# A change to a kernel

A Trainium2 kernel in raw Bass. Each change is traced through the code before it is run; then its result is given, and at the end why.

## The inputs

From the reference program:

~~~python
kernel_name = 'mk_conv_seq_d1_conv_nchw256_fca91c'
_drawn_inputs = setup_inputs
def setup_inputs(seed: int = 0):
    np.random.seed(seed)
    _w = jnp.asarray
    def _rec_inputs():
        import jax
        import jax.numpy as jnp
        _gk = jax.random.key(seed)
        x = -0.0002091 + 1 * jax.random.normal(jax.random.fold_in(_gk, 1), (32, 256, 56, 56), jnp.float32)
        return x
    x = _rec_inputs()
    def _L0_conv_setup():
        import jax, jax.numpy as jnp
        import numpy as np
        N, C, H, W = (32, 256, 56, 56)
        COUT = 256
        E = 4
        D = 64
        EPS = 1e-05
        def _batchnorm(x, scale, bias):
            m = jnp.mean(x, axis=(0, 2, 3), keepdims=True)
            v = jnp.var(x, axis=(0, 2, 3), keepdims=True)
            xn = (x - m) * jax.lax.rsqrt(v + EPS)
            return xn * scale[None, :, None, None] + bias[None, :, None, None]
        key = jax.random.key(seed)
        ks = jax.random.split(key, 8)
        x = jax.random.normal(ks[0], (N, C, H, W), dtype=jnp.float32)
        dw_w = jax.random.normal(ks[1], (C, 1, 3, 3), dtype=jnp.float32) * 0.1
        bn1_scale = jnp.ones((C,), jnp.float32)
        bn1_bias = jnp.zeros((C,), jnp.float32)
        proj_w = jax.random.normal(ks[2], (D, C), dtype=jnp.float32) * 0.05
        proj_b = jnp.zeros((D,), jnp.float32)
        prototypes = jax.random.normal(ks[3], (E, D), dtype=jnp.float32) * 0.02
        gamma = jnp.array(1.0, jnp.float32)
        expert_w = jax.random.normal(ks[4], (E, COUT, C), dtype=jnp.float32) * 0.05
        bn2_scale = jnp.ones((COUT,), jnp.float32)
        bn2_bias = jnp.zeros((COUT,), jnp.float32)
        return {'x': x, 'dw_w': dw_w, 'bn1_scale': bn1_scale, 'bn1_bias': bn1_bias, 'proj_w': proj_w, 'proj_b': proj_b, 'prototypes': prototypes, 'gamma': gamma, 'expert_w': expert_w, 'bn2_scale': bn2_scale, 'bn2_bias': bn2_bias}
    _L0_conv_all = _L0_conv_setup()
    _L0_conv_in = {k: v for k, v in _L0_conv_all.items() if k in ('dw_w', 'bn1_scale', 'bn1_bias', 'proj_w', 'proj_b', 'prototypes', 'gamma', 'expert_w', 'bn2_scale', 'bn2_bias', )}
    del _L0_conv_all
    return {
        "x": x,
        "L0_conv_dw_w": _L0_conv_in["dw_w"],
        "L0_conv_bn1_scale": _L0_conv_in["bn1_scale"],
        "L0_conv_bn1_bias": _L0_conv_in["bn1_bias"],
        "L0_conv_proj_w": _L0_conv_in["proj_w"],
        "L0_conv_proj_b": _L0_conv_in["proj_b"],
        "L0_conv_prototypes": _L0_conv_in["prototypes"],
        "L0_conv_gamma": _L0_conv_in["gamma"],
        "L0_conv_expert_w": _L0_conv_in["expert_w"],
        "L0_conv_bn2_scale": _L0_conv_in["bn2_scale"],
        "L0_conv_bn2_bias": _L0_conv_in["bn2_bias"],
    }
def setup_inputs(seed=0):
    import zlib
    import numpy as np
    out = dict(_drawn_inputs(seed))
    spreads = {'L0_conv_bn1_scale': (1.0, 0.2),
     'L0_conv_bn1_bias': (0.0, 0.1),
     'L0_conv_proj_b': (0.0, 0.676),
     'L0_conv_bn2_scale': (1.0, 0.2),
     'L0_conv_bn2_bias': (0.0, 0.1)}
    factors = {}
    for name, (base, spread) in spreads.items():
        noise = np.random.default_rng([zlib.crc32(name.encode()), seed]).standard_normal(out[name].shape)
        drawn = base * np.exp(spread * noise) if base else spread * noise
        out[name] = jnp.asarray(drawn.astype(out[name].dtype))
    for name, factor in factors.items():
        out[name] = (out[name] * factor).astype(out[name].dtype)
    return out
~~~

## The kernel

This version passes the check below. Parts that the changes do not touch are left out, as marked.

~~~python
from contextlib import ExitStack
import concourse.bass as bass
from concourse import mybir
fp32 = mybir.dt.float32
f32r = mybir.dt.float32r
ALU = mybir.AluOpType
ACT = mybir.ActivationFunctionType
AX = mybir.AxisListType
N, C, H, W = 32, 256, 56, 56
E, D, COUT = 4, 64, 256
EPS = 1e-5
P = 128
G = C // P
HW = H * W
PIX = N * HW
IMAGES = 2
BLOCKS0 = P // 32
QUARTER = HW // 4
Q_ROWS = H // 4
SUB_ROWS = Q_ROWS // 2
ROWS = 8
# ... lines 22 to 29 stand in the diff
TILES = 4
CH = TILES * P
CHUNKS = PIX // CH
# ... lines 33 to 40 stand in the diff
    if isinstance(value, int) and value <= 0:
        return
    engine.wait_ge(sem, value)
def exists(unit):
    return not isinstance(unit, int) or unit >= 0
def build(nc, x, dw, bn1s, bn1b, projT, projb, proto, protoT, gamma, expT, bn2s, bn2b, out):
    conv = nc.dram_tensor("conv_scratch", (G, P, PIX), fp32, kind="Internal").ap()
    mixd = nc.dram_tensor("mixed_scratch", (G, P, PIX), fp32, kind="Internal").ap()
    x_units = x.rearrange("n (g p) h w -> (n g) p (h w)", g=G)
    out_units = out.rearrange("n (g p) h w -> (n g) p (h w)", g=G)
    conv_images = conv.rearrange("g p (n q) -> g n p q", n=N)
    conv_quarters = conv.rearrange("g (b c) (n a q) -> g n b a c q", c=32, n=N, a=4)
    mix_units = mixd.rearrange("g p (n q) -> n g p q", n=N)
    conv_chunks = conv.rearrange("g p (c q) -> c p g q", q=CH)
    mix_blocks = mixd.rearrange("g (h i) (c a q) -> c a i (g h) q", i=32, a=4, q=P)
    blocks_dram = [nc.dram_tensor(f"block_stats{n}", (P, blocks * 3), fp32, kind="Internal").ap()
                   for n, blocks in enumerate((BLOCKS0, BLOCKS))]
    ctx = ExitStack()
    with ctx:
        def sb(name, shape, dt=fp32):
            return ctx.enter_context(nc.sbuf_tensor(name, shape, dt))
        def sem(name):
            return ctx.enter_context(nc.semaphore(name))
        xb = sb("x_ring", [P, RING, HW])
        yb = sb("conv_ring", [P, RING, HW])
        stack = xb
        conv1, x1 = yb[:, 0:IMAGES], yb[:, IMAGES:2 * IMAGES]
        conv0 = sb("conv_blocks", [P, BLOCKS0, QUARTER])
        stack_w = sb("stack_weights", [P, BLOCKS0, 3, 32])
# ... lines 70 to 76 stand in the diff
        wload = yb[:, 0, 0:G * E * COUT].rearrange("p (k n) -> p k n", k=G)
        pload = yb[:, 1, 0:G * D].rearrange("p (k n) -> p k n", k=G)
        wh = sb("experts_high", [P, G, E * COUT], f32r)
        wl = sb("experts_low", [P, G, E * COUT], f32r)
        proj_for_high = sb("proj_high_low", [P, G, 2 * D], f32r)
        proj_for_low = sb("proj_none_high", [P, G, 2 * D], f32r)
        q_cross = sb("q_cross", [D, CH])
        qq = sb("q_and_square", [P, 2, CH])
        to_dist = sb("to_dist", [P, 32])
        logit_rows = sb("logit_rows", [P, 2, P])
        logit_t = sb("logit_pixels", [P, TILES, 32])
        top = sb("top_logit", [P, TILES])
        centered = sb("centered", [P, 2, TILES, E])
        ex = sb("exps", [P, 2, TILES, E])
        total = sb("exp_sum", [P, TILES])
        inv_total = sb("exp_sum_inverse", [P, TILES])
# ... lines 93 to 99 stand in the diff
        minus_mean = sb("image_minus_mean", [P, IMAGES])
        block_sum = sb("block_sum", [P, IMAGES, BLOCKS0])
# ... lines 102 to 108 stand in the diff
        block_mv = sb("block_mean_var", [P, BLOCKS, 2])
        block_st = sb("block_stats_out", [P, BLOCKS, 3])
        channel_st = sb("channel_stats", [P, G, 4, 3])
        bnp = sb("bn_params", [P, 4, G])
        mv = sb("mean_var", [P, G, 2])
        var_eps, root_of = sb("var_eps", [P, G]), sb("root_of_var", [P, G])
        inverse, newton = sb("inverse_root", [P, G]), sb("newton", [P, G])
        aff = sb("bn_affine", [P, 2, 2, G])
        qb = sb("proj_bias", [P, 1])
        gam = sb("gamma_signs", [P, 3])
        pro = sb("prototypes", [P, D])
        prosq = sb("prototypes_sq", [P, D])
        pn2 = sb("prototype_norms", [P, 2])
# ... lines 122 to 130 stand in the diff
        stack_done, stack_copied = sem("stack_done"), sem("stack_copied")
        block_summed, block_mean, block_squared = sem("block_summed"), sem("block_mean"), sem("block_squared")
        blocks_kept = sem("blocks_kept")
        conv0_out = [sem(f"conv0_stored{b}") for b in range(BLOCKS0)]
        conv1_out = [sem(f"conv1_stored{m}") for m in range(IMAGES)]
        setup, norm_step = sem("setup_steps"), sem("norm_steps")
        tap_added, mean_ready = sem("tap_added"), sem("image_mean_ready")
        image_summed, stats1_kept = sem("image_summed"), sem("stats1_kept")
        junk_written = sem("junk_written")
        body_aggregated, stats2_kept = sem("body_aggregated"), sem("stats2_kept")
        blocks_out, blocks_in, blocks_ready = sem("block_stats_stored"), sem("block_stats_loaded"), sem("block_stats_ready")
        cross_ready, q_ready = sem("q_cross_ready"), sem("q_ready")
        turned, top_ready = sem("logits_turned"), sem("top_ready")
        total_ready, inverse_ready, expert_added = sem("total_ready"), sem("inverse_ready"), sem("expert_added")
        part_done, part_copied = sem("conv_part_done"), sem("conv_part_copied")
        conv_ready = sem("conv_ready")
        var_ready, root_ready, norm_ready = sem("var_ready"), sem("root_ready"), sem("norm_ready")
        conv_in = [sem(f"conv_loaded{i}") for i in range(SLOTS)]
        y_high, y_low = sem("y_high"), sem("y_low")
        q_done, qq_ready = sem("q_done"), sem("qq_ready")
        dist_done, logits_ready = sem("dist_done"), sem("logits_ready")
        centered_ready, exp_ready, gates_ready = sem("centered_ready"), sem("exp_ready"), sem("gates_ready")
        experts_done, mix_begun, mixed = sem("experts_done"), sem("mix_begun"), sem("mixed")
        transposed, mix_measured = sem("transposed"), sem("mix_measured")
        mix_out = [sem(f"mix_stored{i}") for i in range(SLOTS)]
        x_again = [sem(f"x_reloaded{i}") for i in range(RING)]
        mix_in = [sem(f"mix_reloaded{i}") for i in range(RING)]
        summed, out_ready = sem("residual_added"), sem("out_ready")
# ... lines 159 to 165 stand in the diff
            with engine.Fori(2, its - 1) as it:
                body(it, False)
            body(its - 1, True)
        def i_bank(b, half):
            return 2 * (b % 2) + half
# ... lines 171 to 180 stand in the diff
                sp.dma_start(qb[D:P, :], projb.rearrange("(p a) -> p a", a=1)).then_inc(params, 16)
                sp.dma_start(pload, projT.rearrange("(k p) d -> p k d", k=G)).then_inc(params, 16)
                sp.dma_start(wload, expT.rearrange("(k p) n -> p k n", k=G)).then_inc(params, 16)
                sp.wait_ge(cleared, 1)
# ... lines 185 to 204 stand in the diff
                    more = not (last and m + 1 >= IMAGES)
                    for b in range(BLOCKS0):
                        sp.wait_ge(stack_copied, 2 * (BLOCKS0 * n + b + 1))
                        for a in range(4):
                            sp.dma_start(conv_quarters[0, n, b, a], conv0[32 * a:32 * a + 32, b, :]
                                         ).then_inc(conv0_out[b], 16)
                        if more:
                            load_block(n + 1, b)
                    if exists(n - 1):
                        store_group1(n - 1, (m - 1) % IMAGES)
# ... lines 215 to 221 stand in the diff
                             ).then_inc(blocks_out, 16)
            def blocks_from_dram(n, blocks):
                sp.wait_ge(blocks_out, 16 * (n + 1))
                with nc.allow_non_contiguous_dma(reason="small, once"):
                    for b in range(blocks):
# ... lines 227 to 269 stand in the diff
                    ahead = k + RING - 1
# ... lines 271 to 282 stand in the diff
        @block.gpsimd
        def _(pool):
            nc.gpsimd.memset(ident[:, :], 0.0).then_inc(ident_cleared, 1)
# ... lines 286 to 291 stand in the diff
                    pool.wait_ge(y_high, c + 1)
                    nc.gpsimd.tensor_tensor(yl[:, j], y32[:, j % 2], yh[:, j].bitcast(fp32),
                                            ALU.subtract).then_inc(y_low, 1)
            staged(pool, ITS2, body2)
        @block.scalar
        def _(act):
            act.wait_ge(params, 16 * N_PARAM_DMAS)
            nc.scalar.activation(prosq[:, :], pro[:, :], ACT.Square, accum_out=pn2[:, 0:1]).then_inc(norms_ready, 1)
            def copy_block(n, it, m, b):
                wait(act, conv0_out[b], 64 * n)
                wait(act, block_squared, BLOCKS0 * (n - 1) + b + 1)
                for s_ in range(2):
# ... lines 304 to 306 left out
                    nc.scalar.activation(conv0[:, b, s_ * size:(s_ + 1) * size], banks[i_bank(b, s_)][:, 0:size],
                                         ACT.Copy).then_inc(stack_copied, 1)
            def measure_block(n, m, b):
                i = BLOCKS0 * n + b
                if b == 0:
                    wait(act, blocks_kept, n - 1)
                act.wait_ge(stack_copied, 2 * (i + 1))
                wait(act, block_squared, i)
# ... lines 315 to 317 left out
                nc.scalar.activation(block_minus_mean[:, m, b:b + 1], block_sum[:, m, b:b + 1], ACT.Copy,
                                     scale=-1.0 / QUARTER).then_inc(block_mean, 1)
# ... lines 320 to 322 left out
            def measure_image(n, m):
                act.wait_ge(conv_ready, n + 1)
                wait(act, stats1_kept, n - IMAGES + 1)
                for h in range(2):
                    wait(act, junk_written, 4 * n + h)
                    nc.scalar.activation(junk1, conv1[:, m, h * HALF:(h + 1) * HALF], ACT.Identity,
                                         accum_out=halves[:, m, 0, h:h + 1]).then_inc(junk_written, 1)
                act.wait_ge(junk_written, 4 * n + 2)
                nc.scalar.activation(image_sum[:, m:m + 1], halves[:, m, 0, 0:1], ACT.Identity,
                                     bias=halves[:, m, 0, 1:2]).then_inc(image_summed, 1)
                act.wait_ge(image_summed, n + 1)
                nc.scalar.activation(minus_mean[:, m:m + 1], image_sum[:, m:m + 1], ACT.Copy,
                                     scale=-1.0 / HW).then_inc(mean_ready, 1)
                act.wait_ge(mean_ready, n + 1)
                for h in range(2):
                    wait(act, junk_written, 4 * n + 2 + h)
# ... lines 339 to 344 stand in the diff
                    for b in range(BLOCKS0):
# ... lines 346 to 366 stand in the diff
            root(0)
            act.wait_ge(norm_ready, 1)
            def relu(c, it, j, piece):
                if piece == 0:
                    act.wait_ge(conv_in[j % SLOTS], 16 * (it + 1 + j // SLOTS))
                    wait(act, y_low, c - 1)
                    wait(act, experts_done, 2 * TILES * (c - SLOTS + 1))
                g = piece // 2
                y = (y32[:, j % 2], yh[:, j % SLOTS])[piece % 2]
                done = nc.scalar.activation(y[:, g].rearrange("p (t a i) -> p a t i", t=TILES, i=32),
                                            cv[:, j % SLOTS, g].rearrange("p (a t i) -> p a t i", t=TILES, i=32),
                                            ACT.Relu,
                                            scale=aff[:, 0, 0, g:g + 1], bias=aff[:, 0, 1, g:g + 1])
                if piece == 3:
                    done.then_inc(y_high, 1)
            def cross(c, j):
                act.wait_ge(q_done, c + 1)
                wait(act, q_ready, c)
# ... lines 385 to 388 left out
            def logits(c, j):
                act.wait_ge(dist_done, c + 1)
                wait(act, centered_ready, c - 1)
                nc.scalar.activation(logit_rows[:, j % 2], q_ps[:, 0:P], ACT.Identity,
                                     scale=gam[:, 2:3], bias=pn2[:, 1:2]).then_inc(logits_ready, 1)
            def exps(c, j):
                act.wait_ge(centered_ready, c + 1)
                wait(act, gates_ready, c - 1)
                nc.scalar.activation(ex[:, j % 2], centered[:, j % 2], ACT.Exp).then_inc(exp_ready, 1)
            def begin_mix(c, j, t):
# ... lines 399 to 401 left out
                wait(act, transposed, TILES * (c - 1) + t + 1)
# ... lines 403 to 434 left out
            staged(act, ITS2, body2)
            root(1)
            def body3(it, last):
                for k in range(RING):
                    act.wait_ge(summed, RING * it + k + 1)
                    nc.scalar.activation(xb[:, k, :], xb[:, k, :], ACT.Relu,
                                         bias=aff[:, 1, 1, k % G:k % G + 1]).then_inc(out_ready, 1)
# ... lines 442 to 449 stand in the diff
                sums = banks[i_bank(b, s_)][:, 0:SUB_ROWS * W].rearrange("p (h w) -> p h w", w=W)
                image = stack[:, b, :].rearrange("p (h w) -> p h w", w=W)
                for d, dx in enumerate((0, -1, 1)):
                    w0, w1 = span(dx, W)
                    for a in range(4):
                        h0 = a * Q_ROWS + s_ * SUB_ROWS
                        done = nc.tensor.matmul(sums[32 * a:32 * a + 32, :, w0:w1], stack_w[:, b, dx + 1, :],
# ... lines 457 to 483 stand in the diff
                wait(pe, logits_ready, c)
                passes = [(w, y, k) for k in range(G) for w, y in ((proj_for_high, yh), (proj_for_low, yl))]
                for i, (w, y, k) in enumerate(passes):
                    done = nc.tensor.matmul(q_ps[:, :], w[:, k, :], y[:, j % SLOTS, k, :],
                                            start=i == 0, stop=i == len(passes) - 1)
                done.then_inc(q_done, 1)
            def distances(c, j):
                pe.wait_ge(qq_ready, c + 1)
                pixels = qq[:, j % 2, :].rearrange("p (t a i) -> p a t i", t=TILES, i=32)
                for a in range(4):
                    done = nc.tensor.matmul(q_ps[32 * a:32 * a + 32, 0:P], to_dist[:, :], pixels[:, a],
                                            start=True, stop=True)
                done.then_inc(dist_done, 1)
            def experts(c, j, t, halves=(0, 1)):
                for half in halves:
                    if half == 0:
                        wait(pe, expert_added, (E - 2) * (TILES * c + t - 2) + 1)
                    else:
                        wait(pe, mixed, TILES * c + t - 1)
                    passes = [(y, w, k) for k in range(G) for y, w in ((yh, wh), (yh, wl), (yl, wh))]
                    for i, (y, w, k) in enumerate(passes):
                        done = nc.tensor.matmul(expert_ps[t % 2][half][:, :], y[:, j, k, t * P:(t + 1) * P],
                                                w[:, k, half * BANK:(half + 1) * BANK],
                                                start=i == 0, stop=i == len(passes) - 1)
                    done.then_inc(experts_done, 1)
# ... lines 509 to 524 left out
            staged(pe, ITS2, body2)
        @block.vector
        def _(dve):
            steps = [0]
            def then(instruction):
                instruction.then_inc(setup, 1)
                steps[0] += 1
                dve.wait_ge(setup, steps[0])
            nc.vector.memset(pro[:, :], 0.0)
            then(nc.vector.memset(to_dist[:, :], 0.0))
# ... lines 535 to 543 stand in the diff
                nc.vector.tensor_tensor(low, whole, high.bitcast(fp32), ALU.subtract)
            nc.vector.memset(proj_for_low[:, :, 0:D].bitcast(fp32), 0.0)
# ... lines 546 to 575 stand in the diff
                        onto = sums[:, h0:h1, w0:w1]
# ... lines 577 to 584 stand in the diff
                dve.wait_ge(block_squared, BLOCKS0 * (n + 1))
                nc.vector.tensor_scalar(st0[:, it, m, :, 1], block_minus_mean[:, m, :], -1.0, None, ALU.mult)
                nc.vector.tensor_copy(st0[:, it, m, :, 2], block_squares[:, m, :]).then_inc(blocks_kept, 1)
            def keep_image(n, it, m):
                dve.wait_ge(junk_written, 4 * (n + 1))
# ... lines 590 to 596 stand in the diff
                norm_steps[0] += 1
                dve.wait_ge(norm_step, norm_steps[0])
            def normalise(n):
                nc.vector.tensor_scalar(var_eps[:, :], mv[:, :, 1], EPS, None, ALU.add).then_inc(var_ready, 1)
                dve.wait_ge(root_ready, n + 1)
                step(nc.vector.reciprocal(inverse[:, :], root_of[:, :]))
                step(nc.vector.tensor_tensor(newton[:, :], inverse[:, :], inverse[:, :], ALU.mult))
                step(nc.vector.tensor_tensor(newton[:, :], newton[:, :], var_eps[:, :], ALU.mult))
                step(nc.vector.tensor_scalar(newton[:, :], newton[:, :], -0.5, 1.5, ALU.mult, ALU.add))
                step(nc.vector.tensor_tensor(inverse[:, :], inverse[:, :], newton[:, :], ALU.mult))
                step(nc.vector.tensor_tensor(aff[:, n, 0], inverse[:, :], bnp[:, 2 * n], ALU.mult))
                step(nc.vector.tensor_tensor(newton[:, :], mv[:, :, 0], aff[:, n, 0], ALU.mult))
                nc.vector.tensor_tensor(aff[:, n, 1], bnp[:, 2 * n + 1], newton[:, :],
                                        ALU.subtract).then_inc(norm_ready, 1)
            def combine_blocks(stats, blocks, count):
                for b in range(blocks):
                    done = nc.vector.bn_aggr(block_mv[:, b, :], stats(b))
                step(done)
                nc.vector.memset(block_st[:, 0:blocks, 0], float(count))
# ... lines 616 to 627 stand in the diff
            def sum_q(c, j):
                dve.wait_ge(cross_ready, c + 1)
                wait(dve, dist_done, c - 1)
                nc.vector.tensor_tensor(qq[0:D, j % 2], q_ps[0:D, :], q_cross[:, :], ALU.add).then_inc(q_ready, 1)
            def turn(c, j):
                dve.wait_ge(logits_ready, c + 1)
                wait(dve, centered_ready, c)
# ... lines 635 to 645 left out
            def sum_exps(c, j):
                dve.wait_ge(exp_ready, c + 1)
                wait(dve, gates_ready, c)
# ... lines 649 to 653 left out
            def gates(c, j):
                dve.wait_ge(inverse_ready, c + 1)
                wait(dve, mixed, TILES * (c - 1))
                nc.vector.tensor_tensor(gate[:, j % 2], ex[:, j % 2],
                                        inv_total[:, :].unsqueeze(2).broadcast_to([P, TILES, E]),
                                        ALU.mult).then_inc(gates_ready, 1)
            def add_expert(c, j, t, e):
# ... lines 661 to 666 left out
                nc.vector.scalar_tensor_tensor(
                    out=mix[:, t], in0=expert_ps[t % 2][e // 2][:, (e % 2) * COUT:(e % 2 + 1) * COUT],
                    scalar=gate[:, j % 2, t, e:e + 1], in1=mix[:, t],
                    op0=ALU.mult, op1=ALU.add).then_inc(expert_added if e < E - 1 else mixed, 1)
            def transpose(c, it, j, t):
                dve.wait_ge(mixed, TILES * c + t + 1)
                if t == 0:
                    wait(dve, mix_out[j], 64 * it)
                    if j % 2 == 0:
                        wait(dve, mix_measured, c - 2)
                nc.vector.transpose(mo[:, j // 2, :, j % 2, t * 32:(t + 1) * 32],
                                    mix[:, t].rearrange("p (b q) -> p b q", q=32)).then_inc(transposed, 1)
            def measure(c, it, j, t):
                if j == 2 and t == 0:
                    wait(dve, stats2_kept, it)
# ... lines 682 to 684 left out
                done = nc.vector.bn_stats(st2[:, pair, b, :], mo[:, pair, b].rearrange("p r q -> p (r q)"))
                if t == TILES - 1:
                    done.then_inc(mix_measured, 1)
            def aggregate(it):
                dve.wait_ge(mix_measured, SLOTS * (it + 1))
                nc.vector.tensor_scalar(st2_all[:, it, :, 0], st2[:, 0, :, 0], float(SLOTS), None, ALU.mult)
                for b in range(BLOCKS):
                    done = nc.vector.bn_aggr(body_mv[:, b, :], st2[:, :, b, :])
                done.then_inc(body_aggregated, 1)
                dve.wait_ge(body_aggregated, it + 1)
                nc.vector.tensor_copy(st2_all[:, it, :, 1], body_mv[:, :, 0])
                nc.vector.tensor_scalar(st2_all[:, it, :, 2], body_mv[:, :, 1], float(SLOTS * P), None,
                                        ALU.mult).then_inc(stats2_kept, 1)
# ... lines 698 to 727 left out
            dve.wait_ge(stats2_kept, ITS2)
            combine_blocks(lambda b: st2_all[:, :, b, :], BLOCKS, CHUNKS * 32 * TILES)
            dve.wait_ge(blocks_in, 16 * (BLOCKS0 + BLOCKS))
# ... lines 731 to 733 left out
            def body3(it, last):
                for k in range(RING):
                    dve.wait_ge(x_again[k], 16 * (it + 1))
                    dve.wait_ge(mix_in[k], 16 * (it + 1))
                    nc.vector.scalar_tensor_tensor(out=xb[:, k, :], in0=xb[:, k, :],
                                                   scalar=aff[:, 1, 0, k % G:k % G + 1], in1=yb[:, k, :],
                                                   op0=ALU.mult, op1=ALU.add).then_inc(summed, 1)
# ... lines 741 to 763 left out
~~~

## The check

Each version is built for the chip and then run in the instruction-level simulator with its race detector on. The run must end, and the outputs must be finite and agree with the reference within bounds. A version can fail by a data race, a semaphore race, a deadlock, NaN or inf, wrong values, a read of memory that it has not written, or a refusal by the build. The simulator fills memory that was never written with NaN and refuses most reads of bytes that still belong to an earlier tile. The race detector takes semaphore waits and drains, with what follows from them, as order. Queue order serves between TensorE's matmuls and transposes, except in the row-tile case below; on another engine it does not order a compute instruction's write after an earlier compute instruction's read, whatever the distance. It also counts as data races, when nothing orders them, two engines on one PSUM bank and 32-partition quadrant, reads included; two matmuls from different row tiles of one tiling mode into one bank and quadrant; and two Pool instructions in which different Q7 cores both read or both write the same 16 partitions, the cores being counted from each operand's start partition. A wait on an engine's compute instruction covers its earlier compute instructions. Most reads of SBUF or PSUM bytes last written under another tensor's name are refused, padding included.

## Change 1, to the kernel above

~~~diff
--- before.py
+++ after.py
@@ -22,8 +22,7 @@
 PARTS = H // ROWS
 TAPS = [(dy, dx) for dy in (-1, 0, 1) for dx in (-1, 0, 1)]
 PE_TAPS = [[(0, 0)], [(0, 0), (-1, 0)]]
-DVE_TAPS = [[t for t in TAPS if t not in on_pe] for on_pe in PE_TAPS]
-MAX_PE_TAPS = max(map(len, PE_TAPS))
+LAST_PE_TAPS = [(0, 0), (-1, 0), (1, 0), (0, -1), (0, 1)]
 HALF = HW // 2
 UNITS = N * G
 RING = 4
@@ -33,8 +32,14 @@
 SLOTS = 4
 BANK = 512
 BLOCKS = COUT // 32
+MO_FROM = 3 * HW - 4 * BLOCKS * P
+assert SLOTS * G * CH <= MO_FROM and 2 * HW <= MO_FROM + 2 * BLOCKS * P
 def tap(dy, dx):
     return 3 * (dy + 1) + dx + 1
+def pe_taps(m, last):
+    return LAST_PE_TAPS if last and m == IMAGES - 1 else PE_TAPS[m]
+def dve_taps(m, last):
+    return [t for t in TAPS if t not in pe_taps(m, last)]
 def span(d, n):
     return max(0, -d), min(n, n - d)
 def wait(engine, sem, value):
@@ -70,7 +75,7 @@
         stack_taps = sb("stack_taps", [P, BLOCKS0, 3])
         ring = xb[:, :, :].rearrange("p r q -> p (r q)")
         cv = ring[:, 0:SLOTS * G * CH].rearrange("p (s g q) -> p s g q", s=SLOTS, g=G)
-        mo = ring[:, SLOTS * G * CH:2 * SLOTS * G * CH].rearrange("p (s b r q) -> p s b r q", s=2, b=BLOCKS, r=2)
+        mo = ring[:, MO_FROM:3 * HW].rearrange("p (s b r q) -> p s b r q", s=2, b=BLOCKS, r=2)
         y32 = sb("y_full", [P, 2, G, CH])
         yh = sb("y_high", [P, SLOTS, G, CH], f32r)
         yl = sb("y_low", [P, SLOTS, G, CH], f32r)
@@ -93,7 +98,7 @@
         gate = sb("gates", [P, 2, TILES, E])
         mix = sb("mix_ring", [P, TILES, COUT])
         ident = sb("identity", [P, P])
-        diag = sb("tap_diagonals", [P, MAX_PE_TAPS, P])
+        diag = sb("tap_diagonals", [P, len(LAST_PE_TAPS), P])
         taps = sb("taps", [P, 9])
         halves = sb("half_sums", [P, IMAGES, 2, 2])
         image_sum = sb("image_sum", [P, IMAGES])
@@ -102,7 +107,8 @@
         block_minus_mean = sb("block_minus_mean", [P, IMAGES, BLOCKS0])
         block_squares = sb("block_squares", [P, IMAGES, BLOCKS0])
         st0 = sb("stats_group0", [P, N // IMAGES, IMAGES, BLOCKS0, 3])
-        st1 = sb("stats_group1", [P, N // IMAGES, IMAGES, 3])
+        st1 = sb("stats_group1", [P, N // IMAGES + PARTS, IMAGES, 3])
+        st1_flat = st1[:, :, :, :].rearrange("p i m s -> p (i m) s")
         st2 = sb("stats2_now", [P, 2, BLOCKS, 6])
         body_mv = sb("body_mean_var", [P, BLOCKS, 2])
         st2_all = sb("stats2", [P, CHUNKS // SLOTS, BLOCKS, 3])
@@ -122,9 +128,11 @@
         banks = [ctx.enter_context(nc.psum_tensor(f"bank{i}", [P, BANK], fp32)) for i in range(8)]
         expert_ps = [(banks[0], banks[1]), (banks[2], banks[3])]
         q_ps = banks[4]
-        params = sem("params_loaded")
+        params, taps_in = sem("params_loaded"), sem("taps_loaded")
         ident_cleared, ident_ready = sem("ident_cleared"), sem("ident_ready")
-        cleared, norms_ready, weights_ready = sem("cleared"), sem("norms_ready"), sem("weights_ready")
+        cleared, norms_ready = sem("cleared"), sem("norms_ready")
+        taps_ready, weights_ready = sem("tap_weights_ready"), sem("weights_ready")
+        edges_cleared, last_measured = sem("stack_edges_cleared"), sem("last_image_measured")
         stack_cleared = sem("stack_cleared")
         stack_in = [sem(f"stack_loaded{b}") for b in range(BLOCKS0)]
         x1_in = [sem(f"x1_loaded{m}") for m in range(IMAGES)]
@@ -159,7 +167,7 @@
         out_stored = [sem(f"out_stored{i}") for i in range(RING)]
         block = ctx.enter_context(nc.Block())
         ITS1, ITS2, ITS3 = N // IMAGES, CHUNKS // SLOTS, UNITS // RING
-        N_PARAM_DMAS = 17
+        N_TAP_DMAS, N_PARAM_DMAS = 4, 13
         def staged(engine, its, body):
             body(0, False)
             body(1, False)
@@ -171,10 +179,19 @@
         @block.sync
         def _(sp):
             with nc.allow_non_contiguous_dma(reason="small parameters, once"):
-                sp.dma_start(taps[:, :], dw[P:C, :]).then_inc(params, 16)
                 for d in range(3):
                     sp.dma_start(stack_taps[32 * d:32 * d + 32],
-                                 dw[0:P, 3 * d:3 * d + 3].rearrange("(b c) t -> c b t", c=32)).then_inc(params, 16)
+                                 dw[0:P, 3 * d:3 * d + 3].rearrange("(b c) t -> c b t", c=32)).then_inc(taps_in, 16)
+                sp.dma_start(taps[:, :], dw[P:C, :]).then_inc(taps_in, 16)
+            def load_block(n, b):
+                for d in range(3):
+                    h0, h1 = span(d - 1, H)
+                    sp.dma_start(stack[32 * d:32 * d + 32, b, h0 * W:h1 * W],
+                                 x_units[n * G, 32 * b:32 * b + 32, (h0 + d - 1) * W:(h1 + d - 1) * W]
+                                 ).then_inc(stack_in[b], 16)
+            load_block(0, 0)
+            load_block(0, 1)
+            with nc.allow_non_contiguous_dma(reason="small parameters, once"):
                 sp.dma_start(gam[:, 0:1], gamma.partition_broadcast(P)).then_inc(params, 16)
                 for i, v in enumerate((bn1s, bn1b, bn2s, bn2b)):
                     sp.dma_start(bnp[:, i, :], v.rearrange("(g p) -> p g", g=G)).then_inc(params, 16)
@@ -185,20 +202,14 @@
                 sp.dma_start(to_dist[0:D, 0:E], protoT).then_inc(params, 16)
                 for j in range(4):
                     sp.dma_start(pro[32 * j:32 * j + E, :], proto).then_inc(params, 16)
-            def load_block(n, b):
-                for d in range(3):
-                    h0, h1 = span(d - 1, H)
-                    sp.dma_start(stack[32 * d:32 * d + 32, b, h0 * W:h1 * W],
-                                 x_units[n * G, 32 * b:32 * b + 32, (h0 + d - 1) * W:(h1 + d - 1) * W]
-                                 ).then_inc(stack_in[b], 16)
             def load_group1(n, m):
                 sp.dma_start(x1[:, m, :], x_units[n * G + 1]).then_inc(x1_in[m], 16)
             def store_group1(n, m):
                 sp.wait_ge(conv_ready, n + 1)
                 sp.dma_start(conv_images[1, n], conv1[:, m, :]).then_inc(conv1_out[m], 16)
-            for b in range(BLOCKS0):
-                load_block(0, b)
             load_group1(0, 0)
+            load_block(0, 2)
+            load_block(0, 3)
             def body1(it, last):
                 for m in range(IMAGES):
                     n = IMAGES * it + m
@@ -215,7 +226,6 @@
                     if more:
                         load_group1(n + 1, (m + 1) % IMAGES)
             staged(sp, ITS1, body1)
-            store_group1(N - 1, IMAGES - 1)
             def blocks_to_dram(n, blocks):
                 sp.wait_ge(blocks_ready, n + 1)
                 sp.dma_start(blocks_dram[n], block_st[:, 0:blocks, :].rearrange("p b s -> p (b s)")
@@ -227,43 +237,59 @@
                         sp.dma_start(channel_st[32 * (b % 4):32 * (b % 4) + 32, b // 4],
                                      blocks_dram[n][:, 3 * b:3 * b + 3].rearrange("(a i) s -> i a s", a=4)
                                      ).then_inc(blocks_in, 16)
+            def load_chunk(c, slot):
+                sp.dma_start(cv[:, slot], conv_chunks[c]).then_inc(conv_in[slot], 16)
+            assert (SLOTS - 1) * CH <= HW
+            for b in range(BLOCKS0):
+                sp.wait_ge(conv0_out[b], 64)
+            sp.wait_ge(conv1_out[0], 16)
+            for c in range(SLOTS - 1):
+                load_chunk(c, c)
             blocks_to_dram(0, BLOCKS0)
+            blocks_from_dram(0, BLOCKS0)
+            store_group1(N - 1, IMAGES - 1)
             for b in range(BLOCKS0):
                 sp.wait_ge(conv0_out[b], 64 * N)
             for m in range(IMAGES):
                 sp.wait_ge(conv1_out[m], 16 * ITS1)
-            def load_chunk(c, slot):
-                sp.dma_start(cv[:, slot], conv_chunks[c]).then_inc(conv_in[slot], 16)
-            for c in range(SLOTS - 1):
-                load_chunk(c, c)
-            blocks_from_dram(0, BLOCKS0)
             def load_x(n, g, slot):
                 sp.dma_start(yb[:, slot, :], x_units[n * G + g]).then_inc(x_again[slot], 16)
-            sp.wait_ge(junk_written, 4 * N)
-            for k in range(RING):
-                load_x(k // G, k % G, k)
+            def load_mix(n, g, slot):
+                sp.dma_start(xb[:, slot, :], mix_units[n, g]).then_inc(mix_in[slot], 16)
+            sp.wait_ge(junk_written, 4 * (N - 1))
+            sp.wait_ge(last_measured, 1)
             def body2(it, last):
                 for j in range(SLOTS):
                     c = SLOTS * it + j
                     if not (last and j + SLOTS - 1 >= SLOTS):
                         wait(sp, y_high, c)
                         load_chunk(c + SLOTS - 1, (j + SLOTS - 1) % SLOTS)
+                    if isinstance(it, int) and it == 0:
+                        load_x(j // G, j % G, j)
+                    if last and j == 2:
+                        for stored in mix_out:
+                            sp.wait_ge(stored, 64 * (ITS2 - 1))
+                        load_mix(3 // G, 3 % G, 3)
+                    if last and j == 3:
+                        sp.wait_ge(y_high, CHUNKS)
+                        load_mix(0, 0, 0)
                     sp.wait_ge(transposed, TILES * (c + 1))
                     for a in range(4):
                         sp.dma_start(mix_blocks[c, a], mo[32 * a:32 * a + 32, j // 2, :, j % 2]).then_inc(mix_out[j], 16)
             staged(sp, ITS2, body2)
-            for j in range(SLOTS):
+            for j in range(2):
+                sp.wait_ge(mix_out[j], 64 * ITS2)
+            sp.wait_ge(mix_measured, CHUNKS - 2)
+            load_mix(0, 1, 1)
+            blocks_to_dram(1, BLOCKS)
+            blocks_from_dram(1, BLOCKS)
+            for j in range(2, SLOTS):
                 sp.wait_ge(mix_out[j], 64 * ITS2)
             sp.wait_ge(mix_measured, CHUNKS)
-            blocks_to_dram(1, BLOCKS)
-            blocks_from_dram(1, BLOCKS)
-            def load_mix(n, g, slot):
-                sp.dma_start(xb[:, slot, :], mix_units[n, g]).then_inc(mix_in[slot], 16)
+            load_mix(1, 0, 2)
             def load_pair(n, g, slot):
                 load_x(n, g, slot)
                 load_mix(n, g, slot)
-            for k in range(RING - 1):
-                load_mix(k // G, k % G, k)
             def body3(it, last):
                 for k in range(RING):
                     u = RING * it + k
@@ -271,12 +297,10 @@
                     slot = ahead % RING
                     sp.wait_ge(out_ready, u + 1)
                     sp.dma_start(out_units[u], xb[:, k, :]).then_inc(out_stored[k], 16)
-                    if not (last and ahead >= RING):
+                    first = isinstance(u, int) and u == 0
+                    if not first and not (last and ahead >= RING):
                         wait(sp, out_stored[slot], 16 * (it + ahead // RING))
-                        if isinstance(u, int) and u == 0:
-                            load_mix(ahead // G, ahead % G, slot)
-                        else:
-                            load_pair(2 * it + ahead // G, ahead % G, slot)
+                        load_pair(2 * it + ahead // G, ahead % G, slot)
             staged(sp, ITS3, body3)
             for k in range(RING):
                 sp.wait_ge(out_stored[k], 16 * ITS3)
@@ -286,6 +310,8 @@
             pool.wait_ge(ident_cleared, 1)
             nc.gpsimd.affine_select(out=ident[:, :], in_=ident[:, :], compare_op=ALU.not_equal, fill=1.0, base=0,
                                     pattern=[[-1, P]], channel_multiplier=1).then_inc(ident_ready, 1)
+            for b in range(1, BLOCKS0):
+                nc.gpsimd.memset(stack[96:128, b, :], 0.0).then_inc(stack_cleared, 1)
             def body2(it, last):
                 for j in range(SLOTS):
                     c = SLOTS * it + j
@@ -339,6 +365,15 @@
                     nc.scalar.activation(junk1, conv1[:, m, h * HALF:(h + 1) * HALF], ACT.Square,
                                          bias=minus_mean[:, m:m + 1],
                                          accum_out=halves[:, m, 1, h:h + 1]).then_inc(junk_written, 1)
+            def copy_parts(n, it, m):
+                wait(act, conv1_out[m], 16 * it)
+                wait(act, junk_written, 4 * (n - 1))
+                if isinstance(n, int) and n < IMAGES:
+                    act.wait_ge(weights_ready, 1)
+                for r in range(PARTS):
+                    act.wait_ge(part_done, PARTS * n + r + 1)
+                    nc.scalar.activation(conv1[:, m, r * ROWS * W:(r + 1) * ROWS * W],
+                                         banks[4 + r % 4][:, 0:ROWS * W], ACT.Copy).then_inc(part_copied, 1)
             def body1(it, last):
                 for m in range(IMAGES):
                     n = IMAGES * it + m
@@ -346,21 +381,15 @@
                         copy_block(n, it, m, b)
                         if b < BLOCKS0 - 1:
                             measure_block(n, m, b)
-                        if b == 1 and exists(n - IMAGES):
-                            measure_image(n - IMAGES, m)
-                    wait(act, conv1_out[m], 16 * it)
-                    wait(act, junk_written, 4 * (n - 1))
-                    for r in range(PARTS):
-                        act.wait_ge(part_done, PARTS * n + r + 1)
-                        nc.scalar.activation(conv1[:, m, r * ROWS * W:(r + 1) * ROWS * W],
-                                             banks[4 + r % 4][:, 0:ROWS * W], ACT.Copy).then_inc(part_copied, 1)
+                        if b == 1:
+                            if exists(n - IMAGES):
+                                measure_image(n - IMAGES, m)
+                            copy_parts(n, it, m)
                     measure_block(n, m, BLOCKS0 - 1)
             junk0 = mix[:, :, :].rearrange("p t n -> p (t n)")[:, 0:QUARTER]
             junk1 = y32[:, :, :, :].rearrange("p a g q -> p (a g q)")[:, 0:HALF]
-            act.wait_ge(weights_ready, 1)
             staged(act, ITS1, body1)
-            for m in range(IMAGES):
-                measure_image(N - IMAGES + m, m)
+            measure_image(N - 2, 0)
             def root(n):
                 act.wait_ge(var_ready, n + 1)
                 nc.scalar.activation(root_of[:, :], var_eps[:, :], ACT.Sqrt).then_inc(root_ready, 1)
@@ -442,8 +471,8 @@
             staged(act, ITS3, body3)
         @block.tensor
         def _(pe):
-            pe.wait_ge(weights_ready, 1)
-            pe.wait_ge(stack_cleared, 1)
+            pe.wait_ge(taps_ready, 1)
+            pe.wait_ge(edges_cleared, 1)
             def stacked(n, b, s_):
                 i = 2 * (BLOCKS0 * n + b) + s_
                 wait(pe, stack_copied, i - 3)
@@ -457,27 +486,30 @@
                                                 image[:, h0:h0 + SUB_ROWS, w0 + dx:w1 + dx],
                                                 start=d == 0, stop=d == 2)
                 done.then_inc(stack_done, 1)
-            def diagonal(n, m, r):
+            def diagonal(n, m, r, on_pe):
                 wait(pe, part_copied, PARTS * n + r - 3 if r >= 4 else PARTS * (n - 1) + (r + 5 if r < 3 else 4))
                 image = x1[:, m, :].rearrange("p (h w) -> p h w", w=W)
                 sums = banks[4 + r % 4][:, 0:ROWS * W].rearrange("p (h w) -> p h w", w=W)
-                for i, (dy, dx) in enumerate(PE_TAPS[m]):
+                for i, (dy, dx) in enumerate(on_pe):
                     (h0, h1), (w0, w1) = span(dy, H), span(dx, W)
                     h0, h1 = max(h0, r * ROWS), min(h1, (r + 1) * ROWS)
                     done = nc.tensor.matmul(sums[:, h0 - r * ROWS:h1 - r * ROWS, w0:w1], diag[:, i, :],
                                             image[:, h0 + dy:h1 + dy, w0 + dx:w1 + dx],
-                                            start=i == 0, stop=i == len(PE_TAPS[m]) - 1)
+                                            start=i == 0, stop=i == len(on_pe) - 1)
                 done.then_inc(part_done, 1)
             def body1(it, last):
                 for m in range(IMAGES):
                     n = IMAGES * it + m
                     for b in range(BLOCKS0):
+                        if isinstance(n, int) and n == 0 and b:
+                            pe.wait_ge(stack_cleared, b)
                         pe.wait_ge(stack_in[b], 48 * (n + 1))
                         for s_ in range(2):
                             stacked(n, b, s_)
-                    pe.wait_ge(x1_in[m], 16 * (it + 1))
-                    for r in range(PARTS):
-                        diagonal(n, m, r)
+                        if b == 1:
+                            pe.wait_ge(x1_in[m], 16 * (it + 1))
+                            for r in range(PARTS):
+                                diagonal(n, m, r, pe_taps(m, last))
             staged(pe, ITS1, body1)
             def project(c, j):
                 pe.wait_ge(y_low, c + 1)
@@ -535,9 +567,21 @@
             nc.vector.memset(to_dist[D:P, 0:E], 1.0).then_inc(cleared, 1)
             nc.vector.memset(stack[0:32, :, 0:W], 0.0)
             nc.vector.memset(stack[64:96, :, HW - W:HW], 0.0)
-            nc.vector.memset(stack[96:128, :, :], 0.0).then_inc(stack_cleared, 1)
+            nc.vector.memset(stack[96:128, 0, :], 0.0).then_inc(edges_cleared, 1)
+            then(nc.vector.memset(stack_w[:, :, :, :], 0.0))
+            dve.wait_ge(ident_ready, 1)
+            dve.wait_ge(taps_in, 16 * N_TAP_DMAS)
+            for d in range(3):
+                own = slice(32 * d, 32 * d + 32)
+                for b in range(BLOCKS0):
+                    for dx in range(3):
+                        nc.vector.tensor_scalar(stack_w[own, b, dx, :], ident[own, own],
+                                                stack_taps[own, b, dx:dx + 1], None, ALU.mult)
+            for i, (dy, dx) in enumerate(LAST_PE_TAPS):
+                done = nc.vector.tensor_scalar(diag[:, i, :], ident[:, :], taps[:, tap(dy, dx):tap(dy, dx) + 1],
+                                               None, ALU.mult)
+            done.then_inc(taps_ready, 1)
             dve.wait_ge(params, 16 * N_PARAM_DMAS)
-            dve.wait_ge(ident_ready, 1)
             for whole, high, low in ((wload, wh[:, :, :], wl[:, :, :]),
                                      (pload[:, :, 0:D], proj_for_high[:, :, 0:D], proj_for_high[:, :, D:2 * D])):
                 then(nc.vector.tensor_copy(high, whole))
@@ -546,30 +590,25 @@
             nc.vector.tensor_copy(proj_for_low[:, :, D:2 * D], pload[:, :, 0:D])
             nc.vector.memset(st0[:, :, :, :, 0], float(QUARTER))
             nc.vector.memset(st1[:, :, :, 0], float(HW))
-            then(nc.vector.memset(stack_w[:, :, :, :], 0.0))
             nc.vector.tensor_scalar(to_dist[0:D, 0:E], to_dist[0:D, 0:E], -2.0, None, ALU.mult)
             then(nc.vector.tensor_scalar(gam[:, 1:2], gam[:, 0:1], -1.0, None, ALU.mult))
             then(nc.vector.tensor_tensor(gam[:, 2:3], gam[:, 0:1], gam[:, 1:2], ALU.min))
             dve.wait_ge(norms_ready, 1)
-            nc.vector.tensor_tensor(pn2[:, 1:2], pn2[:, 0:1], gam[:, 2:3], ALU.mult)
-            for d in range(3):
-                own = slice(32 * d, 32 * d + 32)
-                for b in range(BLOCKS0):
-                    for dx in range(3):
-                        nc.vector.tensor_scalar(stack_w[own, b, dx, :], ident[own, own],
-                                                stack_taps[own, b, dx:dx + 1], None, ALU.mult)
-            for i, (dy, dx) in enumerate(max(PE_TAPS, key=len)):
-                done = nc.vector.tensor_scalar(diag[:, i, :], ident[:, :], taps[:, tap(dy, dx):tap(dy, dx) + 1],
-                                               None, ALU.mult)
-            done.then_inc(weights_ready, 1)
+            nc.vector.tensor_tensor(pn2[:, 1:2], pn2[:, 0:1], gam[:, 2:3], ALU.mult).then_inc(weights_ready, 1)
             def body1(it, last):
-                between = [len(taps_) - 1 for taps_ in DVE_TAPS]
+                between = [len(dve_taps(m, False)) - 1 for m in range(IMAGES)]
                 for m in range(IMAGES):
                     n = IMAGES * it + m
                     dve.wait_ge(part_copied, PARTS * (n + 1))
                     image = x1[:, m, :].rearrange("p (h w) -> p h w", w=W)
                     sums = conv1[:, m, :].rearrange("p (h w) -> p h w", w=W)
-                    for i, (dy, dx) in enumerate(DVE_TAPS[m]):
+                    own_taps = dve_taps(m, last)
+                    for i, (dy, dx) in enumerate(own_taps):
+                        if last and m == IMAGES - 1 and i == len(own_taps) - 1:
+                            keep_blocks(n, it, m)
+                            dve.wait_ge(blocks_kept, N)
+                            combine_blocks(lambda b: st0[:, :, :, b, :].rearrange("p i m s -> p (i m) s"),
+                                           BLOCKS0, N * QUARTER)
                         if i:
                             dve.wait_ge(tap_added, sum(between) * it + sum(between[:m]) + i)
                         (h0, h1), (w0, w1) = span(dy, H), span(dx, W)
@@ -577,8 +616,9 @@
                         done = nc.vector.scalar_tensor_tensor(
                             out=onto, in0=image[:, h0 + dy:h1 + dy, w0 + dx:w1 + dx],
                             scalar=taps[:, tap(dy, dx):tap(dy, dx) + 1], in1=onto, op0=ALU.mult, op1=ALU.add)
-                        done.then_inc(tap_added if i < between[m] else conv_ready, 1)
-                    keep_blocks(n, it, m)
+                        done.then_inc(tap_added if i < len(own_taps) - 1 else conv_ready, 1)
+                    if not (last and m == IMAGES - 1):
+                        keep_blocks(n, it, m)
                     if exists(n - IMAGES):
                         keep_image(n - IMAGES, it - 1, m)
             def keep_blocks(n, it, m):
@@ -590,7 +630,6 @@
                 nc.vector.tensor_scalar(st1[:, it, m, 1:2], minus_mean[:, m:m + 1], -1.0, None, ALU.mult)
                 nc.vector.tensor_tensor(st1[:, it, m, 2:3], halves[:, m, 1, 0:1], halves[:, m, 1, 1:2],
                                         ALU.add).then_inc(stats1_kept, 1)
-            staged(dve, ITS1, body1)
             norm_steps = [0]
             def step(instruction):
                 instruction.then_inc(norm_step, 1)
@@ -616,12 +655,17 @@
                 nc.vector.tensor_copy(block_st[:, 0:blocks, 1], block_mv[:, 0:blocks, 0])
                 nc.vector.tensor_scalar(block_st[:, 0:blocks, 2], block_mv[:, 0:blocks, 1], float(count), None,
                                         ALU.mult).then_inc(blocks_ready, 1)
-            dve.wait_ge(blocks_kept, N)
-            combine_blocks(lambda b: st0[:, :, :, b, :].rearrange("p i m s -> p (i m) s"), BLOCKS0, N * QUARTER)
-            for m in range(IMAGES):
-                keep_image(N - IMAGES + m, ITS1 - 1, m)
-            dve.wait_ge(stats1_kept, N)
-            step(nc.vector.bn_aggr(mv[:, 1, :], st1[:, :, :, :].rearrange("p i m s -> p (i m) s")))
+            staged(dve, ITS1, body1)
+            dve.wait_ge(conv_ready, N)
+            for r in range(PARTS):
+                at = N - 1 + 2 * r
+                done = nc.vector.bn_stats(st1_flat[:, at:at + 2, :].rearrange("p i s -> p (i s)"),
+                                          conv1[:, IMAGES - 1, r * ROWS * W:(r + 1) * ROWS * W])
+            done.then_inc(last_measured, 1)
+            keep_image(N - 2, ITS1 - 1, 0)
+            dve.wait_ge(last_measured, 1)
+            dve.wait_ge(stats1_kept, N - 1)
+            step(nc.vector.bn_aggr(mv[:, 1, :], st1_flat[:, 0:N - 1 + 2 * PARTS, :]))
             dve.wait_ge(blocks_in, 16 * BLOCKS0)
             step(nc.vector.bn_aggr(mv[:, 0, :], channel_st[:, 0]))
             normalise(0)
~~~

### Trace

1. Hunks in order.
- `LAST_PE_TAPS`, `pe_taps`, `dve_taps`: image 31 gets five TensorE taps.
- `MO_FROM`; `mo` moves inside `xb`.
- `diag` grows to 5 taps; `st1` grows by `PARTS` rows; `st1_flat`.
- New semaphores `taps_in`, `taps_ready`, `edges_cleared`, `last_measured`; DMA counts 4 and 13.
- Sync: taps and stack blocks 0, 1 load before the parameters; first chunk loads and group-0 statistics move ahead of `store_group1(31)`; `load_x` moves into trip 0; `load_mix` moves early.
- Pool clears `stack[96:128, 1..3]`.
- Scalar: `copy_parts` at b == 1; the leading `weights_ready` wait moves into it; only image 30 is measured at the end.
- Tensor: new start waits; diagonals at b == 1.
- Vector: weights earlier; `combine_blocks` inside the last image; `bn_stats` on image 31.

2. Sizes. HW = 3136, CH = 512. `cv` covers ring 0..4096. `MO_FROM` = 9408 − 4096 = 5312, so pair 0 is 5312..7360 and pair 1 is 7360..9408. Slots of `xb` start at 0, 3136, 6272, 9408. Both asserts hold: 4096 ≤ 5312, 6272 ≤ 7360; also 1536 ≤ 3136. SBUF grows by 3×512 + 7×24 = 1704 bytes a partition; no total is formed. The old 17 DMAs less the four tap DMAs give 13.

3. Start. `taps_in` is waited only at its full 64. `taps_ready` sits on the last `diag` write and covers the `stack_w` writes; the `stack_w` memset is closed by `then`. `pe_taps` lists are prefixes of `LAST_PE_TAPS`, so `diag[:, i]` matches for every image. Vector edge memsets touch partitions 0:32 row 0 and 64:96 row 55; the DMAs for d = 0 and d = 2 write rows 1..55 and 0..54, which are disjoint. Pool gives `stack_cleared` 1, 2, 3 in order, and TensorE waits b before block b of image 0. The three Pool memsets use the same partitions 96:128 from the same start, hence the same cores.

4. Does dropping `act.wait_ge(weights_ready, 1)` expose anything? `conv1` slots 0, 1 alias `wload` and `pload`; `copy_parts` waits `weights_ready` for n = 0, 1, and that increment follows the Vector reads. `conv0`, `junk0` and `block_sum` are not touched by setup. `x1` is `yb` slots 2, 3, apart from `wload`.

5. New order of pass one, n = 2. Scalar: copies b0, b1, `measure_image(0)`, `copy_parts(2)`, copies b2, b3. TensorE: b0, b1, diagonals, b2, b3. Block 2 waits `stack_copied ≥ i−3`, the copy of b0, made before `copy_parts`. Diagonal r ≥ 4 waits for parts that Scalar copies in that same call. `copy_parts(2)` waits `conv1_out[0] ≥ 16`; Sync stores image 0 at the end of its n = 1 trip, which needs only Scalar's image-1 copies and `conv_ready` 1. It waits `junk_written ≥ 4`, given just before by `measure_image(0)`. No cycle appears.

6. Is `x1` reloaded under a reader? `load_group1(n+1)` follows `store_group1(n−1)`, which waits `conv_ready ≥ n`; that follows Vector's taps and, through `part_copied`, TensorE's diagonals of n−1. That wait settles it.

7. Last image on Vector. `between` = [7, 6], sum 13. For it = 15, m = 1 four taps remain: increments bring `tap_added` to 203, 204, 205; waits are 195+7+i = 203, 204, 205 for i = 1..3; the fourth tap raises `conv_ready` to 32. `keep_blocks(31)` waits `block_squared ≥ 128`, which Scalar reaches without Vector's image 31. `combine_blocks` and `step` are defined before `staged` now runs. `stats1_kept` counts images 0..29 plus 30, which is 31 = N−1. `junk_written` ends at 124, matching `4 * (N - 1)` and the wait of `keep_image(30)`.

8. Statistics of image 31. `st1_flat` has 46 triples; `at` runs 31..43, writing triples 31..44, each pair from 448 elements. `bn_aggr` reads 0..44: 31 kept images and 14 new triples. `bn_stats` yields six values, and `measure` with `aggregate` already treats them as count, mean, count×variance triples. The counts memset into 31..44 are overwritten much later, after waits that follow `weights_ready`.

9. Early chunk loads into `xb`, the stack. Slots 0..2 cover ring 0..3072, stack block 0. The waits `conv0_out[b] ≥ 64` and `conv1_out[0] ≥ 16` look weak. Sync has, however, waited `stack_copied ≥ 256` in its last trip, which follows every stacked matmul, so the overwrite is ordered. The data read is pixels 0..1536, image 0 only. Could 64 be met by later stores? Scalar waited `conv0_out[b] ≥ 64n` before each `stack_copied` that Sync awaited, so every threshold was passed in order and the first 64 are image 0's. The same holds for `conv1_out[0]` through `copy_parts`. The last `load_block` DMAs completed before TensorE read them.

10. `load_x` into `yb` in trip 0. Readers of `conv1`: Scalar (`junk_written ≥ 124`), Vector's taps (`conv_ready ≥ 32`), `bn_stats` (`last_measured`), stores (`conv1_out ≥ 256`). Readers of `x1`: covered by `conv_ready ≥ 32`. All four waits stand before `body2`.

11. `load_mix(1, 1, 3)` at last trip, j = 2. Slot 3 starts at 9408, outside `cv` and `mo`. It reads image 1, pixels 3136..6272, chunks 6..12; the waits at 64×48 cover chunks 0..191. Is 3072 unambiguous on `mix_out[0]` with chunk 192's stores in flight? The transpose of chunk 192 waited `mix_out[0] ≥ 3072` and Sync waited `transposed` before those stores, so the value was reached first.

12. `load_mix(0, 0, 0)` at j = 3 overwrites 0..3136 of `cv`; `y_high ≥ 196` follows the last `relu`, and each chunk load was waited by a `relu`. `mo` begins above it.

13. `load_mix(0, 1, 1)` overwrites 3136..6272: the tail of `cv` and part of pair 0. The stores of j = 0, 1 are waited at 64×49. Does `mix_measured ≥ 194` cover `bn_stats` on pair 0? `transpose` waits `mix_measured ≥ c−2` for even j before overwriting a pair: c = 4 waits 2, freeing pair 0 of trip 0. So pair p of trip it is released at 4it+2p+2, for it = 48 and p = 0 at 194. The line that sets `pair` is among those left out; the count agrees with this reading. Slot 2, 6272..9408, loads after `mix_out[2]`, `mix_out[3]` and `mix_measured ≥ 196`.

14. Pass three. Each slot has one `x_again` and one `mix_in` increment; units are (0,0), (0,1), (1,0), (1,1) in slots 0..3. At u = 0 nothing loads; u = 1 has ahead = 4, waits `out_stored[0] ≥ 16`, loads unit 4. `block_st` is rewritten only in pass two's end, far after its first store completed and was read back.

15. Weighing. No fault follows from the printed lines. The riskiest new access is `load_mix(0, 1, 1)` over pair 0 of `mo`, closed by `sp.wait_ge(mix_measured, CHUNKS - 2)` and the two `mix_out` waits; next come the early chunk loads, closed by the last `stack_copied` wait. The version is expected to pass.

Verdict before the run: it passes the check (chance of passing: 72 in 100).

### Result

The version failed with a data race.

~~~text
RaceCondition: Serialization hazard (Pool instruction with Q7 core 6 writing SBUF partitions 96-111 then Pool instruction with Q7 core 0 writing SBUF partitions 96-111): the earlier instruction is Pool instruction #7 and engine Pool is only synchronized with Pool instructions through #5 when the current instruction issues; two Q7 cores both reading, or both writing, the same 16 SBUF partitions at the same time can corrupt data and hang the Pool engine (seen on trn2 hardware). Make the Pool engine wait for the earlier instruction's completion before it issues the current one.
Earlier instruction:
I-1049 :  PL TensorScalarAffineSelect out=[dt.float32@identity_set:[[128, 128], [1, 128]]] in=[R[Pool_val_1065353216_1050], dt.float32@identity_set:[[128, 128], [1, 128]]] base=0 pattern=[[-1, 128]] channel_multiplier=1 compare_op=AluOpType.not_equal fill_value=nan  update:S[ident_ready]++1
Current instruction:
I-1052 :  PL Memset out=[dt.float32@x_ring_set+1207360:[[12544, 32], [1, 3136]]] mode=Const constant=0  update:S[stack_cleared]++1
~~~

## Trying a fix

The earlier instruction is the `affine_select` on `ident`: it starts at partition 0, so Q7 core 6 writes partitions 96-111. The current one is the new memset of `stack[96:128, b, :]`: cores are counted from partition 96, so core 0 writes 96-111. `pool.wait_ge(ident_cleared, 1)` covers only the memset of `ident`; nothing waits for `ident_ready` before the new loop, so the two may overlap, in different tensors but on the same partitions. The added memset loop set it off. A repair can make Pool wait for `ident_ready`. One wait before the loop serves all three memsets, which agree among themselves in cores. The 128-partition subtraction in `body2` is already ordered after them: TensorE waits `stack_cleared` up to 3, and Pool's `y_high` wait follows from that work.

~~~diff
--- before.py
+++ after.py
@@ -311,4 +311,5 @@
             nc.gpsimd.affine_select(out=ident[:, :], in_=ident[:, :], compare_op=ALU.not_equal, fill=1.0, base=0,
                                     pattern=[[-1, P]], channel_multiplier=1).then_inc(ident_ready, 1)
+            pool.wait_ge(ident_ready, 1)
             for b in range(1, BLOCKS0):
                 nc.gpsimd.memset(stack[96:128, b, :], 0.0).then_inc(stack_cleared, 1)
~~~

`ident_ready` rises once, on completion of the `affine_select`, and nothing that instruction needs depends on the later memsets, so the wait closes the hazard without a cycle. It changes no count and takes no space. The failure came at the start of the kernel, so later changes are untested: the early chunk loads, the `load_mix` overwrites of `mo` and the statistics of image 31. Recounting their waits shows no fault, but they keep the chance below certainty. Chance of passing: 80 in 100.

The patched version passed the check.

The run confirms that the single wait closes the reported hazard, and that the three memsets and the later subtraction on `yl` need no further Pool wait in the check; the patched version was not run on a chip. The patch cures the fault. It gives up only the overlap of the `affine_select` with the clearing of `stack[96:128, b, :]` for b = 1 to 3.

## Why change 1 failed

The rule, given in the check and by the message, goes by partitions and not by tensors, and counts Q7 cores from each operand's start partition. The Trainium skill's "GPSIMD Engine Reference" says that consecutive Pool instructions are no barrier between cores; the message reports corruption and hangs seen on trn2. Before the change VectorE cleared these rows, so no Pool memset followed the `affine_select`.

The trace in hindsight. Step 3 stopped short at this sentence: "The three Pool memsets use the same partitions 96:128 from the same start, hence the same cores." That holds among the three, but the step never looked at the instruction in front of the first memset, the `affine_select` on all 128 partitions of `ident`. In the failing version `ident_ready` is incremented there, yet of the printed lines only VectorE's wait for it. The neighbour on the other side, the `yl` subtraction, was not visited either, though its `y_high` wait already orders it after the memsets. Step 15's "No fault follows from the printed lines" is therefore false. The counts in steps 2, 7, 8 and 13 recount correctly, and the patched version keeps those lines and passes.

To carry over. When a change adds or moves a Pool instruction, compare it with the Pool instructions before and after it, counting cores from each operand's start partition. Where different cores both write, or both read, the same 16 partitions, even of different tensors, look for a wait on Pool that orders the later instruction after the earlier one's completion, either on its semaphore or on one that follows from it.
